# A change to a kernel

A Trainium2 kernel in raw Bass. Each change is traced through the code before it is run; then its result is given, and at the end why.

## The inputs

The reference program's inputs, by name, type and shape:

~~~text
x: float32 [512, 512]
src: int32 [16384]
dst: int32 [16384]
edge_attr_4: float32 [16384, 4]
edge_attr_8: float32 [16384, 8]
L0_gnn_W_q: float32 [512, 512]
L0_gnn_b_q: float32 [512]
L0_gnn_W_k: float32 [512, 512]
L0_gnn_b_k: float32 [512]
L0_gnn_W_v: float32 [512, 512]
L0_gnn_b_v: float32 [512]
L0_gnn_W_e: float32 [512, 512]
L0_gnn_b_e: float32 [512]
L0_gnn_W_o: float32 [512, 512]
L0_gnn_b_o: float32 [512]
L0_gnn_edge_emb: float32 [64]
L0_gnn_edge_attn: float32 [8, 64]
L0_gnn_ln_g: float32 [512]
L0_gnn_ln_b: float32 [512]
L0_mix_Wqkv: float32 [512, 1536]
L0_ffn_Wg: float32 [512, 8]
L0_ffn_bg: float32 [8]
L0_ffn_W1: float32 [8, 512, 1024]
L0_ffn_W3: float32 [8, 512, 1024]
L0_ffn_W2: float32 [8, 1024, 512]
L1_gnn_W: float32 [1024, 512]
L1_gnn_b: float32 [512]
L1_mix_W_qkv: float32 [512, 1536]
L1_mix_W_out: float32 [512, 512]
L1_mix_b_out: float32 [512]
L1_ffn_gate_w: float32 [8, 512]
L1_ffn_biases: float32 [8]
L1_ffn_w1: float32 [8, 512, 1024]
L1_ffn_w3: float32 [8, 512, 1024]
L1_ffn_w2: float32 [8, 1024, 512]
L1_ffn_sw1: float32 [512, 1024]
L1_ffn_sw3: float32 [512, 1024]
L1_ffn_sw2: float32 [1024, 512]
L2_gnn_Wq: float32 [512, 2048]
L2_gnn_bq: float32 [2048]
L2_gnn_Wk: float32 [512, 2048]
L2_gnn_bk: float32 [2048]
L2_gnn_Wv: float32 [512, 2048]
L2_gnn_bv: float32 [2048]
L2_gnn_Wskip: float32 [512, 2048]
L2_gnn_bskip: float32 [2048]
L2_gnn_Wlin: float32 [2048, 512]
L2_gnn_blin: float32 [512]
L2_gnn_gamma: float32 [512]
L2_gnn_beta: float32 [512]
L2_mix_qkv_w: float32 [1536, 512]
L2_mix_qkv_b: float32 [1536]
L2_mix_out_w: float32 [512, 512]
L2_mix_out_b: float32 [512]
L2_mix_ln_gamma: float32 [512]
L2_mix_ln_beta: float32 [512]
L2_ffn_w_gating: float32 [512, 16]
L2_ffn_w1: float32 [16, 512, 256]
L2_ffn_w2: float32 [16, 256, 512]
L3_gnn_W_up0: float32 [128, 128]
L3_gnn_W_up1: float32 [128, 128]
L3_gnn_W_mlp1: float32 [8, 64]
L3_gnn_W_mlp2: float32 [64, 64]
L3_gnn_W_mlp3: float32 [64, 64]
L3_gnn_W_mlp4: float32 [64, 512]
L3_gnn_W_out0: float32 [256, 128]
L3_gnn_W_out1: float32 [256, 128]
L3_mix_Wq: float32 [512, 512]
L3_mix_bq: float32 [512]
L3_mix_Wk: float32 [512, 512]
L3_mix_bk: float32 [512]
L3_mix_Wv: float32 [512, 512]
L3_mix_bv: float32 [512]
L3_mix_Wo: float32 [512, 512]
L3_mix_bo: float32 [512]
L3_mix_W1: float32 [512, 256]
L3_mix_b1: float32 [256]
L3_mix_W2: float32 [256, 512]
L3_mix_b2: float32 [512]
L3_mix_g1: float32 [512]
L3_mix_be1: float32 [512]
L3_mix_g2: float32 [512]
L3_mix_be2: float32 [512]
L3_ffn_input_patterns: float32 [256, 512]
L3_ffn_process_input_weights: float32 [1024, 256]
L3_ffn_process_values: float32 [1024, 256]
L3_ffn_output_input_weights: float32 [256, 256]
L3_ffn_output_patterns: float32 [256, 512]
~~~

## The kernel

This version passes the check below. Parts that the changes do not touch are left out, as marked.

~~~python
from contextlib import ExitStack
import numpy as np
import concourse.bass as bass
from concourse import mybir
P = 128
NODES = 512
DIM = 512
TILES = NODES // P
CHUNKS = DIM // P
EDGES = 16384
EDGE_TILES = EDGES // P
HEADS = 8
HEAD = DIM // HEADS
BANK = 512
SCRATCHES = 3
# ... lines 16 to 18 left out
F16 = mybir.dt.float16
I32 = mybir.dt.int32
# ... lines 21 to 27 left out
        self.engine, self.sem, self.count = engine, sem, 0
# ... lines 29 to 34 left out
        self.sem, self.value = sem, value
# ... lines 36 to 41 left out
        self.nc, self.stack = nc, stack
# ... lines 43 to 54 left out
    def sb(self, name, shape, dtype=F32):
        return self.stack.enter_context(self.nc.sbuf_tensor(name, shape, dtype))
# ... lines 57 to 65 left out
    def section(self, first, chunks=4, width=512):
        return self.wpool[:, first * 2048:first * 2048 + chunks * width].rearrange("p (c n) -> p c n", c=chunks)
    def bank(self, i):
        return self.psum[:, i, :]
class Stage:
    def __init__(self, core, name):
        self.core, self.name, self.sems = core, name, []
    def __enter__(self):
        core = self.core
# ... lines 75 to 79 left out
        self.block = self.opened.__enter__()
        return self
    def sem(self, name):
        s = self.core.nc.alloc_semaphore(name=f"{self.name}_{name}", num=self.numbers[len(self.sems)])
        self.sems.append(s)
        return s
# ... lines 86 to 89 left out
        self.core.used = [s.num for s in self.sems]
# ... lines 91 to 93 left out
def product(nc, core, out, pairs):
    n = len(pairs)
    for j, (left, right) in enumerate(pairs):
        if right is None:
            last = nc.tensor.transpose(out, left, core.ident[0:left.shape[0], 0:left.shape[0]])
        else:
            last = nc.tensor.matmul(out, left, right, start=(j == 0), stop=(j == n - 1))
    return last
def split_product(nc, out, pairs, start=True, stop=True):
    n = len(pairs)
    for j, ((left, left_low), (right, right_low)) in enumerate(pairs):
        nc.tensor.matmul(out, left, right, start=start and j == 0, stop=False)
        nc.tensor.matmul(out, left, right_low, start=False, stop=False)
        last = nc.tensor.matmul(out, left_low, right, start=False, stop=stop and j == n - 1)
    return last
class Tile:
    def __init__(self, parts, engine, loads=()):
        self.parts, self.engine, self.loads = parts, engine, loads
def products_stage(core, name, tiles, finish, issue=None, params=(), banks=8, ordered=False):
# ... lines 113 to 122 left out
            def _(sp):
                issue(sp)
        @st.block.tensor
        def _(pe):
            for t, tile in enumerate(tiles):
                for load in tile.loads:
                    load().wait(pe)
                if t >= banks:
                    pe.wait_ge(taken[tiles[t - banks].engine], place[t - banks] + 1)
                for rows, c0, c1, pairs in tile.parts:
                    last = product(nc, core, core.bank(t % banks)[0:rows, c0:c1], pairs)
                last.then_inc(filled, 1)
        if order["V"]:
            @st.block.vector
            def _(dve):
                for load in params:
                    load().wait(dve)
                for t in order["V"]:
                    dve.wait_ge(filled, t + 1)
                    if ordered and place[t] > 0:
                        dve.wait_ge(taken["V"], place[t])
                    finish(t, nc.vector, core.bank(t % banks), chain_v).then_inc(taken["V"], 1)
        if order["A"]:
            @st.block.scalar
            def _(act):
                for load in params:
                    load().wait(act)
                for t in order["A"]:
                    act.wait_ge(filled, t + 1)
                    finish(t, nc.scalar, core.bank(t % banks), chain_a).then_inc(taken["A"], 1)
def copy_out(nc, engine, out, in_):
    return nc.vector.tensor_copy(out, in_) if engine is nc.vector else nc.scalar.copy(out, in_)
def transpose_stage(core, name, dst, blocks):
    nc = core.nc
    tiles = [Tile([(P, i * P, (i + 1) * P, [(blocks(i, c), None)]) for i in range(TILES)], "VA"[c % 2])
             for c in range(CHUNKS)]
    products_stage(core, name, tiles, lambda t, e, ps, chain: copy_out(nc, e, dst[:, t, :], ps))
def rows_of(src):
    return lambda i, c: src[:, i, c * P:(c + 1) * P]
def norm_turn_stage(core, name, src, dst, dstT=None, scale=None, shift=None, add=None, issue=None, params=(), also=None):
    nc = core.nc
    stats, moments, deviation = core.stats, core.moments, core.deviation
    with Stage(core, name) as st:
        added, variance_ready, deviation_ready = st.sem("sum_ready"), st.sem("variance_ready"), st.sem("deviation_ready")
# ... lines 167 to 170 left out
            def _(sp):
                issue(sp)
        if add is not None:
            @st.block.gpsimd
            def _(pool):
                for i in range(TILES):
                    nc.gpsimd.tensor_tensor(src[:, i, :], src[:, i, :], add[:, i, :], ALU.add).then_inc(added, 1)
        @st.block.scalar
        def _(act):
            for i in range(TILES):
                act.wait_ge(variance_ready, i + 1)
                nc.scalar.activation(deviation[:, i, 1:2], deviation[:, i, 0:1], ACT.Sqrt).then_inc(deviation_ready, 1)
            for i in range(TILES if dstT is not None else 0):
                act.wait_ge(turned, i + 1)
                nc.scalar.copy(dstT[:, :, i * P:(i + 1) * P], core.bank(i).rearrange("p (c n) -> p c n", c=CHUNKS))
        @st.block.tensor
        def _(pe):
            for i in range(TILES if dstT is not None else 0):
                pe.wait_ge(normed, i + 1)
                product_of = [(core.bank(i)[:, c * P:(c + 1) * P], dst[:, i, c * P:(c + 1) * P]) for c in range(CHUNKS)]
                for out, block in product_of:
                    last = nc.tensor.transpose(out, block, core.ident[:])
                last.then_inc(turned, 1)
# ... lines 194 to 223 left out
def softmax_stage(core, name, units, width, scale=1.0, mask=None, weigh=None, normal=False, keep=None,
                  turned=None, values=None, per_value=1, finish=None, issue=None):
    nc = core.nc
    n, blocks = len(units), width // P
    scores, exps, sums, negmax = core.scores, core.exps, core.sums, core.negmax
# ... lines 229 to 238 left out
            def _(sp):
                issue(sp)
# ... lines 241 to 328 left out
        def _(sp):
            sp.dma_start(core.src_i[:], src_dram).then_inc(landed, 16)
            sp.dma_start(core.dst_i[:], dst_dram).then_inc(landed, 16)
            sp.dma_start(core.x[:], x_dram.rearrange("(i p) d -> p i d", p=P)).then_inc(x_landed, 16)
            sp.wait_ge(x_landed, 16)
        @st.block.gpsimd
        def _(pool):
            nc.gpsimd.memset(core.ident[:], 0.0).then_inc(made, 1)
            nc.gpsimd.memset(core.ones[:], 1.0)
            pool.wait_ge(made, 1)
            nc.gpsimd.affine_select(out=core.ident[:], in_=core.ident[:], compare_op=ALU.not_equal, fill=1.0, base=0,
                                    pattern=[[-1, P]], channel_multiplier=1)
            nc.gpsimd.iota(core.iota_i[:], [[1, NODES]], base=0, channel_multiplier=0).then_inc(made, 1)
        @st.block.vector
        def _(dve):
            dve.wait_ge(landed, 32)
            nc.vector.tensor_copy(core.src_f[:], core.src_i[:])
            nc.vector.tensor_copy(core.dst_f[:], core.dst_i[:])
            dve.wait_ge(made, 2)
            nc.vector.tensor_copy(core.iota[:], core.iota_i[:])
            nc.vector.tensor_copy(core.iota_half, core.iota_i[:])
# ... lines 350 to 390 left out
def weights(dram, cols=None):
    w = dram.rearrange("(c p) n -> p c n", p=P)
    return w if cols is None else w[:, :, cols[0]:cols[1]]
def linear_tiles(left, right, engines, loads=(), width=DIM):
# ... lines 395 to 397 left out
def turned_tiles(right, weight, engines, loads=(), first=0):
# ... lines 399 to 403 left out
    xn, xnT = core.xn, core.xnT
    with ExitStack() as local:
        core.open_pool(local, 11)
        def sb(name, shape, dtype=F32):
            return local.enter_context(nc.sbuf_tensor("g0_" + name, shape, dtype))
        part = [core.section(j) for j in range(11)]
        qT, kT, v, _, xe, mask = part[5:11]
        rows, cols = sb("rows", [P, 6, 512]), sb("cols", [P, 12])
# ... lines 412 to 454 left out
def store_stage(core, out_dram, src):
    nc = core.nc
    with Stage(core, "store") as st:
        stored = st.sem("output_stored")
        @st.block.sync
        def _(sp):
            sp.dma_start(out_dram.rearrange("(i p) d -> p i d", p=P), src[:]).then_inc(stored, 16)
            sp.wait_ge(stored, 16)
# ... lines 463 to 476 left out
        def bank(h):
            return core.bank(h).rearrange("p (c n) -> p c n", c=2)
        @st.block.gpsimd
        def _(pool):
            pool.wait_ge(tops_ready, 1)
            nc.gpsimd.partition_all_reduce(tops[:, 2:4], tops[:, 0:2], P, bass.bass_isa.ReduceOp.max).then_inc(tops_shared, 1)
# ... lines 483 to 560 left out
        def sb(name, shape, dtype=F32):
            return local.enter_context(nc.sbuf_tensor("m0_" + name, shape, dtype))
# ... lines 563 to 577 left out
            def _(sp):
                issue(sp)
# ... lines 580 to 586 left out
            def _(dve):
                for full, marks in ((qT, qlT), (kT, klT)):
                    pairs = full[:].rearrange("p c (n two) -> p c n two", two=2)
                    chain(nc.vector.tensor_tensor(marks[:], pairs[:, :, :, 0], pairs[:, :, :, 1], ALU.add))
                    chain(nc.vector.tensor_scalar(marks[:], marks[:], 0.5, None, ALU.mult))
# ... lines 592 to 633 left out
def linear_attention(core, name, q_turned, k_rows, v_rows, out, epsilon=0.0, factor=None):
# ... lines 635 to 637 left out
        def sb(n, shape):
            return local.enter_context(nc.sbuf_tensor(f"{name}_{n}", shape, F32))
# ... lines 640 to 666 left out
            def _(pe):
                for i in range(TILES):
                    rows = slice(i * P, (i + 1) * P)
                    for j in range(pairs):
                        last = product(nc, core, core.bank(2 * i)[:, j * P:(j + 1) * P], [(q_turned[:, j, rows], kv[:, j, :])])
                    for j in range(pairs if factor is None else 0):
                        last = product(nc, core, core.bank(2 * i + 1)[:, 2 * j:2 * j + 2], [(q_turned[:, j, rows], k_sum[:, j, :])])
                    last.then_inc(ready, 1)
# ... lines 675 to 690 left out
        def _(dve):
            for j, a in enumerate(x):
                nc.vector.tensor_scalar(scratch[j][:], a[:], 0.0, None, ALU.min).then_inc(clamped, 1)
            for j, a in enumerate(x):
                dve.wait_ge(exponed, j + 1)
                nc.vector.scalar_tensor_tensor(out=a[:], in0=a[:], scalar=0.0, in1=scratch[j][:], op0=ALU.max, op1=ALU.add)
        @st.block.scalar
        def _(act):
            for j in range(len(x)):
                act.wait_ge(clamped, j + 1)
                nc.scalar.activation(scratch[j][:], scratch[j][:], ACT.Exp).then_inc(exponed, 1)
# ... lines 702 to 707 left out
        rows = local.enter_context(nc.sbuf_tensor("m1_rows", [P, 1, 512], F32))
# ... lines 709 to 711 left out
            def _(sp):
                for j in range(3):
                    L[j] = core.load(sp, part[j], weights(w["m1_Wqkv"], (j * DIM, (j + 1) * DIM)))
                L[3] = core.load(sp, part[3], weights(w["m1_Wout"]))
                L["rows"] = core.load(sp, rows[:], w["m1_rows"].rearrange("(o r) n -> o r n", o=1).to_broadcast([P, 1, 512]))
# ... lines 717 to 733 left out
        rows = local.enter_context(nc.sbuf_tensor("m2_rows", [P, 5, 512], F32))
        cols = local.enter_context(nc.sbuf_tensor("m2_cols", [P, 4], F32))
# ... lines 736 to 764 left out
class Gate:
    def __init__(self, core, name, local, weight, bias, experts, columns, rule):
        def sb(n, shape, dtype=F32):
            return local.enter_context(core.nc.sbuf_tensor(f"{name}_{n}", shape, dtype))
        self.core, self.experts, self.rule, self.dram = core, experts, rule, (weight, bias)
        self.gate = sb("gate", [P, 4, columns])
        self.w_sb, self.b_sb = sb("weight", [P, 4, experts]), sb("bias", [P, experts])
        self.scores, self.biased = sb("scores", [P, 4, experts]), sb("biased", [P, 4, experts])
# ... lines 773 to 783 left out
        core, experts = self.core, self.experts
        self.bank = core.bank(bank)
# ... lines 786 to 797 left out
    def choose(self, dve):
        core, chain, gate, experts = self.core, self.chain, self.gate, self.experts
        nc = core.nc
        scores, biased, tops, tops_biased = self.scores, self.biased, self.tops, self.tops_biased
# ... lines 802 to 841 left out
def experts_stage(core, name, w1, w3, w2, gates, experts, raw, first_loads):
# ... lines 843 to 845 left out
    with ExitStack() as local, Stage(core, name) as st:
        def sb(n, shape, dtype=F32R):
            return local.enter_context(nc.sbuf_tensor(f"{name}_{n}", shape, dtype))
# ... lines 849 to 855 left out
        ready, silu_ready, h_ready = st.sem("products_ready"), st.sem("silu_ready"), st.sem("hidden_ready")
        h_rounded, h_split = st.sem("hidden_high_ready"), st.sem("hidden_split")
# ... lines 858 to 868 left out
        def piece_source(e, p):
            if p < 4:
                cols = slice((p // 2) * 512, (p // 2 + 1) * 512)
# ... lines 872 to 889 left out
        def _(pe):
            def one(e, b, last):
                for m in range(chunks):
                    if m >= 2:
                        pe.wait_ge(h_ready, chunks * e + m - 1)
                    for j in range(2):
# ... lines 896 to 899 left out
                        cols = slice((m % half) * P, (m % half + 1) * P)
# ... lines 901 to 966 left out
        def _(dve):
# ... lines 968 to 972 left out
            def one(e, b, last):
                for m in range(chunks):
# ... lines 975 to 978 left out
                    nc.vector.tensor_tensor(h_low[:, m, :], h[:, m % 2, :], h_high[:, m, :].bitcast(F32),
                                            ALU.subtract).then_inc(h_split, 1)
# ... lines 981 to 992 left out
            for c in range(CHUNKS):
                dve.wait_ge(x_rounded, c + 1)
                nc.vector.tensor_tensor(x_low[:, c, :], core.xnT[:, c, :], x_high[:, c, :].bitcast(F32),
                                        ALU.subtract).then_inc(x_split, 1)
# ... lines 997 to 999 left out
            over_experts(dve, one)
def layer0_ffn(core, w):
# ... lines 1002 to 1014 stand in the diff
L2_HIDDEN = 256
def capacity_gate_stage(core, weight, coefficient, place):
    nc = core.nc
    E = L2_EXPERTS
    with ExitStack() as local, Stage(core, "f2_gate") as st:
        def sb(n, shape, dtype=F32):
            return local.enter_context(nc.sbuf_tensor(f"f2g_{n}", shape, dtype))
        w_sb, raw, negmax, total = sb("weight", [P, 4, E]), sb("raw", [P, 4, E]), sb("negmax", [P, 4]), sb("total", [P, 4])
        tops, index, index_f = sb("tops", [P, 2, 4, 8]), sb("index", [P, 2, 4, 8], U32), sb("index_f", [P, 2, 4, 8])
        mask, position, kept = sb("mask", [P, 2, 4, E]), sb("position", [P, 2, 4, E]), sb("kept", [P, 2, 4, E])
        rest, share, before = sb("rest", [P, 4, E]), sb("share", [P, 2, 4]), sb("before", [P, P])
# ... lines 1026 to 1031 left out
        def _(sp):
            sp.dma_start(w_sb[:], weights(weight)).then_inc(landed, 16)
        @st.block.gpsimd
        def _(pool):
            nc.gpsimd.affine_select(out=before[:], in_=core.ones[:], compare_op=ALU.is_gt, fill=0.0, base=0,
                                    pattern=[[1, P]], channel_multiplier=-1).then_inc(before_ready, 1)
# ... lines 1038 to 1054 left out
        def _(act):
            act.wait_ge(maxima, 1)
            for i in range(TILES):
                last = nc.scalar.activation(raw[:, i, :], core.bank(0)[:, i * E:(i + 1) * E], ACT.Exp, bias=negmax[:, i:i + 1],
                                            accum_out=total[:, i:i + 1])
                last.then_inc(expd, 1)
# ... lines 1061 to 1101 left out
def layer2_ffn(core, w):
    nc = core.nc
    with ExitStack() as local:
        def sb(n, shape):
            return local.enter_context(nc.sbuf_tensor(f"f2_{n}", shape, F32))
# ... lines 1107 to 1113 left out
        W1 = [core.section(6 + b, 4, L2_HIDDEN) for b in range(2)]
        W2 = [core.section(8 + b, 2, DIM) for b in range(2)]
        pairs = L2_EXPERTS // 2
        L1, L2 = [], []
        def issue(sp):
# ... lines 1119 to 1125 stand in the diff
            combined, turned, entered = st.sem("combine_ready"), st.sem("combine_turned"), st.sem("inputs_ready")
            turn_copied, in_copied = st.sem("turned_copied"), st.sem("inputs_copied")
# ... lines 1128 to 1130 left out
            chained = st.sem("vector_chain")
            def load1(sp, e, b):
                sp.dma_start(W1[b], w["f2_W1"][bass.ds(e, 1)].rearrange("o (c p) n -> p (o c) n", p=P)).then_inc(landed1[b], 16)
            def load2(sp, e, b):
                sp.dma_start(W2[b], w["f2_W2"][bass.ds(e, 1)].rearrange("o (c p) n -> p (o c) n", p=P)).then_inc(landed2[b], 16)
            @st.block.sync
            def _(sp):
                with sp.Fori(1, pairs) as s:
                    for b in range(2):
                        sp.wait_ge(hid_ready, 2 * s + b - 1)
                        load1(sp, 2 * s + b, b)
                    for b in range(2):
                        sp.wait_ge(out_ready, 2 * s + b - 1)
                        load2(sp, 2 * s + b, b)
# ... lines 1145 to 1228 left out
def layer1_gnn(core, w):
    nc = core.nc
    with ExitStack() as local:
        core.open_pool(local, 3)
        sumT, W = core.section(0), core.section(1, 8, DIM)
        rows = local.enter_context(nc.sbuf_tensor("g1_rows", [P, 1, 512], F32))
# ... lines 1235 to 1263 left out
def layer2_gnn(core, w):
    nc = core.nc
    heads = 4
    with ExitStack() as local:
        core.open_pool(local, 12)
        def sb(name, shape):
            return local.enter_context(nc.sbuf_tensor("g2_" + name, shape, F32))
        rows, cols = sb("rows", [P, 7, 512]), sb("cols", [P, 48])
# ... lines 1272 to 1293 left out
        for n in range(heads):
# ... lines 1295 to 1301 left out
            products_stage(core, f"g2_qkv{n}",
                           turned_tiles(core.xnT, Wq, "A", [lambda: L["g2_Wq", n]]) + turned_tiles(core.xnT, Wk, "A", [lambda: L["g2_Wk", n]])
                           + linear_tiles(core.xnT, Wv, "V", [lambda: L["g2_Wv", n]]), finish,
                           params=[lambda: L["rows"], lambda: L["cols"]], issue=load_head(n, after_attention))
            softmax_stage(core, f"g2_attention{n}",
                          [[(qT[:, c, i * P:(i + 1) * P], kT[:, c, :]) for c in range(4)] for i in range(TILES)], NODES,
                          scale=DIM ** -0.5, mask=lambda u: mask[:, u, :], weigh=lambda u: core.edges_to[:, u, :],
# ... lines 1309 to 1324 left out
        norm_turn_stage(core, "g2_norm", v, core.branches, scale=rows[:, 5, :], shift=rows[:, 6, :])
MUL = 128
SILU_2MOM = 1.679177
GROUP = 4
BLOCKS = 8
def edges_stage(core, w, table, sums):
    nc = core.nc
    groups = EDGE_TILES // GROUP
    with ExitStack() as local, Stage(core, "g3_edges") as st:
# ... lines 1334 to 1342 stand in the diff
        raw = sb("messages", [P, 2, BLOCKS * MUL])
        high = [sb(f"messages_high_{b}", [P, GROUP, BLOCKS * MUL], F32R) for b in range(2)]
        low = [sb(f"messages_low_{b}", [P, GROUP, BLOCKS * MUL], F32R) for b in range(2)]
        hot = [sb(f"one_hots_{b}", [P, GROUP, NODES], F32R) for b in range(2)]
        params = st.sem("parameters_landed")
        feat_landed = [st.sem(f"features_landed_{b}") for b in range(2)]
        rows_landed = core.gather_sems
        attr_ready = st.sem("attributes_scaled")
        mlp_ready, mlp_made, tpw_ready = st.sem("mlp_products"), st.sem("mlp_silus"), st.sem("edge_weights_ready")
        t2_ready, vectors_ready, raw_ready = st.sem("w2_s0_ready"), st.sem("vector_a_ready"), st.sem("raw_messages_ready")
# ... lines 1353 to 1359 stand in the diff
        @st.block.sync
# ... lines 1361 to 1369 stand in the diff
                for b in range(2):
                    sp.wait_ge(mlp_ready, 3 * (2 * s + b) - 5)
                    features(2 * s + b, b)
        @st.block.gpsimd
        def _(pool):
            def gather(g, b, first):
                if not first:
                    pool.wait_ge(raw_ready, GROUP * g - GROUP)
                nc.gpsimd.tensor_copy(senders[:, b, :], core.src_i[:, bass.ds(GROUP * g, GROUP)])
                pool.drain()
                for j in range(GROUP):
# ... lines 1381 to 1408 stand in the diff
                    pe.wait_ge(message_ready, GROUP * g + GROUP)
                if half == 0 and not (first and r == 0):
                    pe.wait_ge(added, 4 * g + m + 1)
                out = core.bank(SUM_BANK if half == 0 else 4 + m)
                start, stop = (True, True) if half == 0 else (first, last)
                for j in range(GROUP):
                    for p, part in enumerate((high, low)):
                        done = nc.tensor.matmul(out, hot[b][:, j, m * P:(m + 1) * P],
                                                part[b][:, j, half * BANK:(half + 1) * BANK],
                                                start=start and j == 0 and p == 0, stop=stop and j == GROUP - 1 and p == 1,
# ... lines 1419 to 1424 left out
                    done.then_inc(group_read, 1)
            def group(g, b, use, sum_g, has_next=True, sum_first=False):
# ... lines 1427 to 1451 stand in the diff
            edge_weights(0, 1, first=True)
            group(0, 0, 1, None)
            group(1, 1, 2, 0, sum_first=True)
            with pe.Fori(1, groups // 2 - 1) as s:
                for b in range(2):
                    group(2 * s + b, b, s + 1 + b, 2 * s + b - 1)
            group(groups - 2, 0, groups // 2, groups - 3)
            group(groups - 1, 1, 0, groups - 2, has_next=False)
            for r in range(BLOCKS):
                add_up(groups - 1, r, 1, last=True)
        @st.block.scalar
        def _(act):
# ... lines 1464 to 1470 stand in the diff
                    last = nc.scalar.activation(raw[:, j % 2, (2 + 2 * m) * MUL:(3 + 2 * m) * MUL], t2[:, j % 2, :], ACT.Copy,
                                                scale=attr[:, bass.ds(4 * GROUP * g + 4 * j + m + 1, 1)])
                last.then_inc(vectors_ready, 1)
            def high_part(g, j, b, reused):
                if j == 0 and reused:
                    act.wait_ge(group_read, g - 1)
                act.wait_ge(vectors_ready, GROUP * g + j + 1)
                act.wait_ge(raw_ready, GROUP * g + j + 1)
# ... lines 1479 to 1493 stand in the diff
            act.wait_ge(attr_ready, 1)
            for n in range(3):
                hidden(0, n)
# ... lines 1497 to 1500 left out
            with act.Fori(1, groups // 2 - 1) as s:
# ... lines 1502 to 1506 left out
        def _(dve):
            def link(instruction, g, j, n):
                instruction.then_inc(chained, 1)
                dve.wait_ge(chained, (g * GROUP + j) * LINKS + n)
            def message(g, j, b, use):
                y = [attr[:, bass.ds(4 * GROUP * g + 4 * j + m, 1)] for m in range(4)]
                if j == 0:
                    dve.wait_ge(rows_landed[b], 16 * GROUP * use)
                dve.wait_ge(tpw_ready, GROUP * g + j + 1)
# ... lines 1516 to 1531 left out
            def low_part(g, j, b):
                dve.wait_ge(high_ready, GROUP * g + j + 1)
                nc.vector.tensor_scalar(hot[b][:, j, :], core.iota[:], core.dst_f[:, bass.ds(GROUP * g + j, 1)], None, ALU.is_equal)
                nc.vector.tensor_tensor(low[b][:, j, :], raw[:, j % 2, :], high[b][:, j, :].bitcast(F32),
                                        ALU.subtract).then_inc(message_ready, 1)
            def add(g, m):
                dve.wait_ge(summed, 4 * g + m + 1)
                if m == 0:
                    dve.wait_ge(added, 4 * g + 1)
                to = sums[:, m, 0:BANK]
                nc.vector.tensor_tensor(to, core.bank(SUM_BANK), to, ALU.add).then_inc(added, 1)
            def group(g, b, use, sum_g, has_next=True):
# ... lines 1544 to 1553 left out
                if sum_g is not None:
                    add(sum_g, 2)
                if has_next:
                    message(g + 1, 0, 1 - b, use[1])
                if sum_g is not None:
# ... lines 1559 to 1567 stand in the diff
            message(0, 0, 0, 1)
            message(0, 1, 0, 1)
            group(0, 0, (1, 1), None)
            group(1, 1, (1, 2), 0)
            with dve.Fori(1, groups // 2 - 1) as s:
                for b in range(2):
                    group(2 * s + b, b, (s + 1, s + 1 + b), 2 * s + b - 1)
            group(groups - 2, 0, (groups // 2, groups // 2), groups - 3)
# ... lines 1576 to 1581 left out
def layer3_gnn(core, w):
    nc = core.nc
    with ExitStack() as local:
        core.open_pool(local, 4)
        def sb(name, shape):
            return local.enter_context(nc.sbuf_tensor("g3_" + name, shape, F32))
        Wup, Wout = sb("Wup", [P, 2 * MUL]), sb("Wout", [P, 2, 2 * MUL])
        upT, up = core.section(2), core.section(3)
        sums = core.section(0, 4, BLOCKS * MUL)
# ... lines 1591 to 1606 left out
            def _(sp):
                sp.dma_start(table.rearrange("(i p) d -> p i d", p=P), up).then_inc(stored, 16)
                sp.wait_ge(stored, 16)
# ... lines 1610 to 1614 left out
        scale = 1.0 / (16.0 * 10.0)
# ... lines 1616 to 1625 left out
def flow_stage(core, q, k, v, kse, tmp, factor):
    nc = core.nc
    with ExitStack() as local, Stage(core, "m3_flow") as st:
        sink_in, source_out, sink, source = (local.enter_context(nc.sbuf_tensor(f"m3f_{n}", [P, 4, HEADS], F32))
                                             for n in ("sink_in", "source_out", "sink", "source"))
        total = local.enter_context(nc.sbuf_tensor("m3f_total", [P, HEADS], F32))
# ... lines 1632 to 1639 left out
        def _(act):
            nc.scalar.activation(q, q, ACT.Sigmoid).then_inc(sigmoids, 1)
            nc.scalar.activation(k, k, ACT.Sigmoid).then_inc(sigmoids, 1)
            act.wait_ge(clipped, 1)
            nc.scalar.activation(sink[:], sink[:], ACT.Sigmoid).then_inc(expd, 1)
            nc.scalar.activation(source[:], source[:], ACT.Exp).then_inc(expd, 1)
# ... lines 1646 to 1686 left out
def layer3_mixer(core, w):
    nc = core.nc
    with ExitStack() as local:
        core.open_pool(local, 12)
        part = [core.section(j) for j in range(12)]
        Wq, Wk, Wv, Wo, W1, q, k, v, s0, s1 = part[0:10]
        W1, W2 = core.section(4, 4, 256), core.section(10, 2, DIM)
        core.branch_tmp = part[11]
        rows = local.enter_context(nc.sbuf_tensor("m3_rows", [P, 9, 512], F32))
        cols = local.enter_context(nc.sbuf_tensor("m3_cols", [P, 2], F32))
# ... lines 1697 to 1709 left out
        products_stage(core, "m3_qkv",
# ... lines 1711 to 1713 left out
                       params=[lambda: L["rows"]])
# ... lines 1715 to 1725 left out
        products_stage(core, "m3_up", turned_tiles(s1, W1, "A", [lambda: L["W1"]]),
                       lambda t, e, ps, chain: nc.scalar.activation(uT[:, t, :], ps, ACT.Gelu, bias=cols[:, t:t + 1]),
                       params=[lambda: L["cols"]])
# ... lines 1729 to 1735 left out
def top_stage(core, acts, work, weights_out):
    nc = core.nc
    taken = -1.0e30
    with ExitStack() as local, Stage(core, "f3_top") as st:
        best, negmax, total = (local.enter_context(nc.sbuf_tensor(f"f3_{n}", [P, 4, s], F32))
# ... lines 1741 to 1745 left out
        def _(act):
            for i in range(TILES):
                act.wait_ge(maxima, i + 1)
                nc.scalar.activation(weights_out[:, i, :], acts[:, i, :], ACT.Exp, bias=negmax[:, i, :]).then_inc(expd, 1)
        @st.block.vector
        def _(dve):
            for r in range(TOP // 8):
                src = acts if r == 0 else work
                for i in range(TILES):
                    if r > 0:
                        dve.wait_ge(replaced, (r - 1) * TILES + i + 1)
                    nc.vector.max(best[:, i, :], src[:, i, :]).then_inc(found, 1)
                for i in range(TILES):
                    dve.wait_ge(found, r * TILES + i + 1)
                    if r == 0:
                        nc.vector.tensor_scalar(negmax[:, i, :], best[:, i, 0:1], -1.0, None, ALU.mult).then_inc(maxima, 1)
                    nc.vector.match_replace(work[:, i, :], best[:, i, :], src[:, i, :], taken).then_inc(replaced, 1)
# ... lines 1763 to 1770 left out
def layer3_ffn(core, w):
    nc = core.nc
    with ExitStack() as local:
        core.open_pool(local, 12)
        inT = core.section(0, 2, NODES)
        acts, work, attention = core.section(1, 4, PROCESS), core.section(3, 4, PROCESS), core.section(5, 4, PROCESS)
        attentionT = core.section(1, 8, NODES)
        ip, pw = core.section(7, 4, 256), core.section(8, 2, PROCESS)
        pv, ow, op = core.section(9, 8, 256), core.section(10, 2, 256), core.section(11, 2, DIM)
        aggT = core.section(3, 2, NODES)
        outT = core.section(4, 2, NODES)
        L = {}
# ... lines 1783 to 1789 stand in the diff
                       [Tile([(P, 0, 512, [(inT[:, c, i * P:(i + 1) * P], pw[:, c, n * 512:(n + 1) * 512]) for c in range(2)])], "A",
                             [lambda: L["pw"]]) for i in range(TILES) for n in range(2)],
# ... lines 1792 to 1799 left out
                       lambda t, e, ps, chain: nc.scalar.activation(outT[:, t, :], ps, ACT.Gelu))
        products_stage(core, "f3_patterns", linear_tiles(outT, op, "V", [lambda: L["op"]]),
# ... lines 1802 to 1835 stand in the diff
    return np.concatenate([np.reshape(v, (-1, DIM)) for v in vectors], axis=0)
def layout(a):
    g = a.__getitem__
    emb = np.concatenate([g("L0_gnn_edge_emb")] * HEADS)
    w = {
        "x": g("x"),
        "src": np.reshape(g("src"), (EDGE_TILES, P)).T, "dst": np.reshape(g("dst"), (EDGE_TILES, P)).T,
# ... lines 1843 to 1868 left out
        "g3_mlp4": g("L3_gnn_W_mlp4"),
# ... lines 1870 to 1874 left out
        "f3_ip": g("L3_ffn_input_patterns").T, "f3_pw": g("L3_ffn_process_input_weights").T,
        "f3_pv": g("L3_ffn_process_values"), "f3_ow": g("L3_ffn_output_input_weights").T,
# ... lines 1877 to 1883 stand in the diff
    arrays = layout({name: np.asarray(v) for name, v in inputs.items()})
# ... lines 1885 to 1890 stand in the diff
~~~

## The check

Each version is built for the chip and then run in the instruction-level simulator with its race detector on. The run must end, and the outputs must be finite and agree with the reference within bounds. A version can fail by a data race, a semaphore race, a deadlock, NaN or inf, wrong values, a read of memory that it has not written, or a refusal by the build. The simulator fills memory that was never written with NaN and refuses most reads of bytes that still belong to an earlier tile. The race detector takes semaphore waits and drains, with what follows from them, as order. Queue order serves between TensorE's matmuls and transposes, except in the row-tile case below; on another engine it does not order a compute instruction's write after an earlier compute instruction's read, whatever the distance. It also counts as data races, when nothing orders them, two engines on one PSUM bank and 32-partition quadrant, reads included; two matmuls from different row tiles of one tiling mode into one bank and quadrant; and two Pool instructions in which different Q7 cores both read or both write the same 16 partitions, the cores being counted from each operand's start partition. A wait on an engine's compute instruction covers its earlier compute instructions. Most reads of SBUF or PSUM bytes last written under another tensor's name are refused, padding included.

## Change 1, to the kernel above

~~~diff
--- before.py
+++ after.py
@@ -1002,13 +1002,13 @@
     with ExitStack() as local:
         gates = Gate(core, "f0_gate", local, w["f0_Wg"], w["f0_bg"], 8, 8, "softmax")
         raw, first_loads, issue = first_pieces(core, "f0", local, w["f0_W1"], w["f0_W3"], gates)
-        prepare(core, "f0", issue, add=core.branches)
+        prepare(core, "f0", issue, add=core.added)
         experts_stage(core, "f0_experts", w["f0_W1"], w["f0_W3"], w["f0_W2"], gates, 8, raw, first_loads)
 def layer1_ffn(core, w):
     with ExitStack() as local:
         gates = Gate(core, "f1_gate", local, w["f1_Wg"], w["f1_bg"], 8, 9, "sigmoid")
         raw, first_loads, issue = first_pieces(core, "f1", local, w["f1_W1"], w["f1_W3"], gates)
-        prepare(core, "f1", issue, add=core.branches)
+        prepare(core, "f1", issue, add=core.added)
         experts_stage(core, "f1_experts", w["f1_W1"], w["f1_W3"], w["f1_W2"], gates, 9, raw, first_loads)
 CAPACITY = 128
 L2_EXPERTS = 16
@@ -1119,7 +1119,7 @@
             for b in range(2):
                 L1.append(core.load(sp, W1[b], w["f2_W1"][b:b + 1].rearrange("o (c p) n -> p (o c) n", p=P)))
                 L2.append(core.load(sp, W2[b], w["f2_W2"][b:b + 1].rearrange("o (c p) n -> p (o c) n", p=P)))
-        prepare(core, "f2", issue, add=core.branches)
+        prepare(core, "f2", issue, add=core.added)
         capacity_gate_stage(core, w["f2_Wg"], coefficient, place)
         with Stage(core, "f2_experts") as st:
             landed1, landed2 = [st.sem(f"w1_landed_{b}") for b in range(2)], [st.sem(f"w2_landed_{b}") for b in range(2)]
@@ -1334,9 +1334,13 @@
         def sb(n, shape, dtype=F32):
             return local.enter_context(nc.sbuf_tensor("g3e_" + n, shape, dtype))
         attr = sb("attributes", [P, 4 * EDGE_TILES])
-        W1, W2, W3, W4 = sb("mlp1", [8, 64]), sb("mlp2", [64, P]), sb("mlp3", [64, P]), sb("mlp4", [64, 4 * MUL])
+        W1 = sb("mlp1", [8, P])
+        W_high = [sb(f"mlp{n + 2}_high", [P, width], F32R) for n, width in enumerate((P, P, 4 * MUL))]
+        W_low = [sb(f"mlp{n + 2}_low", [64, width], F32R) for n, width in enumerate((P, P, 4 * MUL))]
+        W_raw = [core.exps[:, 0, 0:P], core.exps[:, 1, 0:P], core.scores[:, 2, :]]
         feat = sb("features", [8, 2, GROUP * P])
-        hid = core.exps[0:64]
+        hid = core.exps
+        hid_parts = sb("hidden_parts", [P, 3, GROUP * P], F32R)
         senders = sb("senders", [P, 2, GROUP], I32)
         t2, dot = (core.scores[:, j, 0:2 * MUL].rearrange("p (b u) -> p b u", b=2) for j in range(2))
         gathered = [core.section(2 + b, GROUP, 4 * MUL) for b in range(2)]
@@ -1353,7 +1357,8 @@
         high_ready, message_ready = st.sem("high_parts_ready"), st.sem("messages_ready")
         summed, added, kept = st.sem("group_summed"), st.sem("sums_added"), st.sem("kept_sums_ready")
         group_read = st.sem("group_read")
-        chained, padded = st.sem("vector_chain"), st.sem("weights_padded")
+        chained, weights_split = st.sem("vector_chain"), st.sem("weights_split")
+        silu_ready, hid_rounded = st.sem("silus_ready"), st.sem("hidden_high_ready")
         LINKS = 3
         MLP_BANK, SUM_BANK = 0, 1
         tpw_bank = lambda j: core.bank(2 + j % 2)
@@ -1361,9 +1366,14 @@
         def _(sp):
             def features(g, b):
                 sp.dma_start(feat[:, b, :], w["g3_feat"][:, bass.ds(g * GROUP * P, GROUP * P)]).then_inc(feat_landed[b], 16)
-            for dst, name in ((attr, "g3_attr"), (W1, "g3_mlp1"), (W2, "g3_mlp2"), (W3, "g3_mlp3"), (W4, "g3_mlp4")):
-                src = w[name].rearrange("p t m -> p (t m)") if name == "g3_attr" else w[name]
-                sp.dma_start(dst[:, 0:src.shape[1]], src).then_inc(params, 16)
+            for cols in (slice(0, 64), slice(64, P)):
+                sp.dma_start(W1[:, cols], w["g3_mlp1"]).then_inc(params, 16)
+                for rows in (slice(0, 64), slice(64, P)):
+                    for n in range(2):
+                        sp.dma_start(W_raw[n][rows, cols], w[f"g3_mlp{n + 2}"]).then_inc(params, 16)
+            for rows in (slice(0, 64), slice(64, P)):
+                sp.dma_start(W_raw[2][rows], w["g3_mlp4"]).then_inc(params, 16)
+            sp.dma_start(attr[:], w["g3_attr"].rearrange("p t m -> p (t m)")).then_inc(params, 16)
             features(0, 0)
             features(1, 1)
             with sp.Fori(1, groups // 2) as s:
@@ -1381,28 +1391,46 @@
                     nc.gpsimd.indirect_dma_start(
                         out=gathered[b][:, j, :], out_offset=None, in_=table,
                         in_offset=bass.IndirectOffsetOnAxis(ap=senders[:, b, j:j + 1].bitcast(U32), axis=0)).then_inc(rows_landed[b], 16)
+            def low_hidden(g, b, use):
+                pool.wait_ge(rows_landed[b], 16 * GROUP * use)
+                for n in range(3):
+                    pool.wait_ge(hid_rounded, 3 * g + n + 1)
+                    nc.gpsimd.tensor_tensor(hid_parts[64:P, n, :], hid[64:P, n, :], hid_parts[64:P, n, :].bitcast(F32),
+                                            ALU.subtract).then_inc(mlp_made, 1)
+                pool.wait_ge(mlp_made, 3 * g + 3)
             gather(0, 0, True)
+            low_hidden(0, 0, 1)
             gather(1, 1, True)
-            with pool.Fori(1, groups // 2) as s:
+            with pool.Fori(0, groups // 2 - 1) as s:
                 for b in range(2):
-                    gather(2 * s + b, b, False)
+                    low_hidden(2 * s + b + 1, 1 - b, s + 1 + b)
+                    gather(2 * s + b + 2, b, False)
+            low_hidden(groups - 1, 1, groups // 2)
         @st.block.tensor
         def _(pe):
-            hidden_weights = (W1, W2, W3)
+            def hidden_product(out, n, cols, transposed):
+                first = (W_high[n - 1][:], hid_parts[:, n - 1, cols])
+                second = (W_low[n - 1][:], hid_parts[0:64, n - 1, cols])
+                for j, (weight, hidden) in enumerate((first, second)):
+                    left, right = (hidden, weight) if transposed else (weight, hidden)
+                    last = nc.tensor.matmul(out, left, right, start=j == 0, stop=j == 1)
+                return last
             def layer(g, b, n, use):
                 if n == 0:
                     pe.wait_ge(feat_landed[b], 16 * use)
                 else:
                     pe.wait_ge(mlp_made, 3 * g + n)
-                right = feat[:, b, :] if n == 0 else hid[:, n - 1, :]
-                product(nc, core, core.bank(MLP_BANK)[0:hidden_weights[n].shape[1], :],
-                        [(hidden_weights[n][:], right)]).then_inc(mlp_ready, 1)
+                if n == 0:
+                    last = product(nc, core, core.bank(MLP_BANK), [(W1[:], feat[:, b, :])])
+                else:
+                    last = hidden_product(core.bank(MLP_BANK), n, slice(0, GROUP * P), False)
+                last.then_inc(mlp_ready, 1)
             def edge_weights(g, j, first=False):
                 if j == 0:
                     pe.wait_ge(mlp_made, 3 * g + 3)
                 if not first:
                     pe.wait_ge(raw_ready, GROUP * g + j - 1)
-                product(nc, core, tpw_bank(j), [(hid[:, 2, j * P:(j + 1) * P], W4[:])]).then_inc(tpw_ready, 1)
+                hidden_product(tpw_bank(j), 3, slice(j * P, (j + 1) * P), True).then_inc(tpw_ready, 1)
             def add_up(g, r, b, first=False, last=False):
                 m, half = r // 2, r % 2
                 if r == 0:
@@ -1427,25 +1455,23 @@
                 def between(*products):
                     for r in products if sum_g is not None else ():
                         add_up(sum_g, r, 1 - b, first=sum_first)
+                if has_next:
+                    layer(g + 1, 1 - b, 0, use)
                 edge_weights(g, 2)
                 between(0)
                 edge_weights(g, 3)
                 between(1)
                 if has_next:
-                    layer(g + 1, 1 - b, 0, use)
-                between(2)
-                if has_next:
                     layer(g + 1, 1 - b, 1, use)
-                between(3, 4)
+                between(2, 3)
                 if has_next:
                     layer(g + 1, 1 - b, 2, use)
-                between(5)
+                between(4, 5)
                 if has_next:
                     edge_weights(g + 1, 0)
                     edge_weights(g + 1, 1)
                 between(6, 7)
-            pe.wait_ge(params, 80)
-            pe.wait_ge(padded, 2)
+            pe.wait_ge(weights_split, 6)
             for n in range(3):
                 layer(0, 0, n, 1)
             edge_weights(0, 0, first=True)
@@ -1464,7 +1490,9 @@
             def hidden(g, n):
                 act.wait_ge(mlp_ready, 3 * g + n + 1)
                 scale = 8 ** -0.5 if n == 0 else SILU_2MOM / 8
-                nc.scalar.activation(hid[:, n, :], core.bank(MLP_BANK)[0:64, :], ACT.Silu, scale=scale).then_inc(mlp_made, 1)
+                nc.scalar.activation(hid[:, n, :], core.bank(MLP_BANK), ACT.Silu, scale=scale).then_inc(silu_ready, 1)
+                act.wait_ge(silu_ready, 3 * g + n + 1)
+                nc.scalar.copy(hid_parts[:, n, :], hid[:, n, :]).then_inc(hid_rounded, 1)
             def vectors(g, j):
                 act.wait_ge(t2_ready, GROUP * g + j + 1)
                 for m in range(3):
@@ -1479,15 +1507,16 @@
                 nc.scalar.copy(high[b][:, j, :], raw[:, j % 2, :]).then_inc(high_ready, 1)
             def group(g, b, reused=True, has_next=True):
                 high_part(g, 0, b, reused)
+                if has_next:
+                    hidden(g + 1, 0)
                 high_part(g, 1, b, reused)
                 vectors(g, 2)
                 high_part(g, 2, b, reused)
                 if has_next:
-                    hidden(g + 1, 0)
+                    hidden(g + 1, 1)
                 vectors(g, 3)
                 high_part(g, 3, b, reused)
                 if has_next:
-                    hidden(g + 1, 1)
                     hidden(g + 1, 2)
                     vectors(g + 1, 0)
                     vectors(g + 1, 1)
@@ -1559,9 +1588,12 @@
                     add(sum_g, 3)
                 if has_next:
                     message(g + 1, 1, 1 - b, use[1])
-            nc.vector.memset(W2[:, 64:P], 0.0).then_inc(padded, 1)
-            nc.vector.memset(W3[:, 64:P], 0.0).then_inc(padded, 1)
-            dve.wait_ge(params, 80)
+            dve.wait_ge(params, 16 * 13)
+            for n in range(3):
+                nc.vector.tensor_copy(W_high[n][:], W_raw[n]).then_inc(weights_split, 1)
+            dve.wait_ge(weights_split, 3)
+            for n in range(3):
+                nc.vector.tensor_tensor(W_low[n][:], W_raw[n][0:64], W_high[n][0:64].bitcast(F32), ALU.subtract).then_inc(weights_split, 1)
             nc.vector.tensor_scalar(attr[:], attr[:], SILU_2MOM / 8, None, ALU.mult).then_inc(attr_ready, 1)
             dve.wait_ge(attr_ready, 1)
             nc.vector.memset(sums[:], 0.0).then_inc(added, 1)
@@ -1783,7 +1815,7 @@
         def issue(sp):
             for name, dst in (("ip", ip), ("pw", pw), ("pv", pv), ("ow", ow), ("op", op)):
                 L[name] = core.load(sp, dst, weights(w["f3_" + name]))
-        prepare(core, "f3", issue, add=core.branches)
+        prepare(core, "f3", issue, add=core.added)
         products_stage(core, "f3_in", turned_tiles(core.xnT, ip, "A", [lambda: L["ip"]]),
                        lambda t, e, ps, chain: nc.scalar.activation(inT[:, t, :], ps, ACT.Gelu))
         products_stage(core, "f3_process",
@@ -1802,34 +1834,27 @@
                        lambda t, e, ps, chain: nc.vector.tensor_tensor(core.x[:, t, :], ps, core.x[:, t, :], ALU.add))
 def prepare(core, name, issue=None, add=None, also=None):
     norm_turn_stage(core, name + "_norm", core.x, core.xn, core.xnT, add=add, issue=issue, also=also)
-def run_layers(core, w):
+def run_layers(core, w, only):
     for layer in range(4):
-        GNN[layer](core, w)
-        MIXER[layer](core, w)
-        FFN[layer](core, w)
+        if only is None or only[1] == str(layer):
+            if only is None or only[0] == "g":
+                GNN[layer](core, w)
+            if only is None or only[0] == "m":
+                if only is not None:
+                    prepare(core, f"l{layer}a")
+                    clear_stage(core, core.branches)
+                MIXER[layer](core, w)
+            if only is None or only[0] == "f":
+                FFN[layer](core, w)
+def clear_stage(core, dst):
+    nc = core.nc
+    with Stage(core, "clear") as st:
+        @st.block.vector
+        def _(dve):
+            nc.vector.memset(dst[:], 0.0)
 GNN = [layer0_gnn, layer1_gnn, layer2_gnn, layer3_gnn]
 MIXER = [layer0_mixer, layer1_mixer, layer2_mixer, layer3_mixer]
 FFN = [layer0_ffn, layer1_ffn, layer2_ffn, layer3_ffn]
-def build(nc, w, out_dram):
-    with ExitStack() as stack:
-        core = Core(nc, stack)
-        sb = core.sb
-        core.x, core.xn, core.xnT = (sb(n, [P, 4, 512]) for n in ("x", "xn", "xnT"))
-        core.branches = sb("branches", [P, 4, 512])
-        core.edges_to, core.edges_from = sb("edges_to", [P, 4, 512]), sb("edges_from", [P, 4, 512])
-        core.ident, core.ones, core.iota = sb("ident", [P, P]), sb("ones", [P, P]), sb("iota", [P, NODES])
-        core.src_i, core.dst_i = sb("src_i", [P, EDGE_TILES], I32), sb("dst_i", [P, EDGE_TILES], I32)
-        core.src_f, core.dst_f = sb("src_f", [P, EDGE_TILES]), sb("dst_f", [P, EDGE_TILES])
-        core.stats, core.moments, core.deviation = sb("stats", [P, 4, 6]), sb("moments", [P, 4, 2]), sb("deviation", [P, 4, 3])
-        core.scores, core.exps = (sb(n, [P, SCRATCHES, 512]) for n in ("scores", "exps"))
-        core.iota_half = core.exps[:, 0, 0:NODES // 2].bitcast(F16)
-        core.iota_i = core.scores[:, 0, :].bitcast(I32)
-        core.sums, core.negmax = sb("sums", [P, 32]), sb("negmax", [P, 32])
-        setup_stage(core, w["src"], w["dst"], w["x"])
-        adjacency_stage(core)
-        transpose_stage(core, "edges_from", core.edges_from, rows_of(core.edges_to))
-        run_layers(core, w)
-        store_stage(core, out_dram, core.x)
 def columns(*vectors):
     return np.concatenate([np.reshape(v, (-1, P)).T for v in vectors], axis=1)
 def row_pack(*vectors):
@@ -1877,7 +1902,7 @@
         "f3_op": g("L3_ffn_output_patterns"),
     }
     return {name: np.ascontiguousarray(v) for name, v in w.items()}
-def kernel(**inputs):
+def kernel(only=None, **inputs):
     import concourse.bacc as bacc
     from concourse.bass_utils import run_bass_kernel_spmd
     nc = bacc.Bacc("TRN2", target_bir_lowering=False, num_devices=1)
@@ -1885,6 +1910,29 @@
     w = {name: nc.dram_tensor("in_" + name, v.shape, mybir.dt.from_np(v.dtype), kind="ExternalInput").ap()
          for name, v in arrays.items()}
     out = nc.dram_tensor("out", (NODES, DIM), F32, kind="ExternalOutput").ap()
-    build(nc, w, out)
+    build(nc, w, out, only)
+    if only is not None:
+        return nc, {"in_" + name: v for name, v in arrays.items()}
     r = run_bass_kernel_spmd(nc, [{"in_" + name: v for name, v in arrays.items()}], core_ids=[0])
     return r.results[0]["out"]
+def build(nc, w, out_dram, only=None):
+    with ExitStack() as stack:
+        core = Core(nc, stack)
+        sb = core.sb
+        core.x, core.xn, core.xnT = (sb(n, [P, 4, 512]) for n in ("x", "xn", "xnT"))
+        core.branches = sb("branches", [P, 4, 512])
+        core.edges_to, core.edges_from = sb("edges_to", [P, 4, 512]), sb("edges_from", [P, 4, 512])
+        core.ident, core.ones, core.iota = sb("ident", [P, P]), sb("ones", [P, P]), sb("iota", [P, NODES])
+        core.src_i, core.dst_i = sb("src_i", [P, EDGE_TILES], I32), sb("dst_i", [P, EDGE_TILES], I32)
+        core.src_f, core.dst_f = sb("src_f", [P, EDGE_TILES]), sb("dst_f", [P, EDGE_TILES])
+        core.stats, core.moments, core.deviation = sb("stats", [P, 4, 6]), sb("moments", [P, 4, 2]), sb("deviation", [P, 4, 3])
+        core.scores, core.exps = (sb(n, [P, SCRATCHES, 512]) for n in ("scores", "exps"))
+        core.iota_half = core.exps[:, 0, 0:NODES // 2].bitcast(F16)
+        core.iota_i = core.scores[:, 0, :].bitcast(I32)
+        core.sums, core.negmax = sb("sums", [P, 32]), sb("negmax", [P, 32])
+        core.added = core.branches if only is None else None
+        setup_stage(core, w["src"], w["dst"], w["x"])
+        adjacency_stage(core)
+        transpose_stage(core, "edges_from", core.edges_from, rows_of(core.edges_to))
+        run_layers(core, w, only)
+        store_stage(core, out_dram, core.branches if only is not None and only[0] != "f" else core.x)
~~~

### Trace

**Step 1. Inventory.**
- f0/f1/f2/f3: `add=core.branches` becomes `core.added`.
- g3 tensors: `W1` is [8,128]; new F32R `W_high[3]`, `W_low[3]` and `hid_parts`; `W_raw` lies in `exps` slots 0 and 1 and `scores` slot 2; `hid` is all 128 partitions of `exps`.
- Semaphores: `padded` goes; `weights_split`, `silu_ready`, `hid_rounded` come.
- SP: parameter loads in halves.
- Pool: `low_hidden` is new, now increments `mlp_made`; the loop shifts.
- PE: `hidden_product`; `layer(g+1,·)` moves earlier; waits on `weights_split`.
- ACT: `hidden` gains a rounding copy; `hidden(g+1,0/1)` moves earlier.
- DVE: two memsets go, six split instructions come.
- `run_layers`, `clear_stage`, `kernel`, `build`: an `only` option.

**Step 2. The `only` path.** With `only=None`, `core.added = core.branches` is set before `setup_stage` and `run_layers`. Every layer runs, `clear_stage` does not, and the stored tensor is `core.x`. `build` is a module function defined before `kernel` is called. The checked run is unchanged here.

**Step 3. Does it fit?** Bytes per partition.
- Core: six [4,512] tensors 49152; ident, ones, iota 3072; src/dst 2048; stats, moments, deviation 176; scores and exps 12288; sums and negmax 256. Sum 66992.
- Layer: pool 4 × 8192 = 32768; Wup and Wout 3072.
- Stage: attr 2048, feat 4096, senders 32, raw 8192, high 32768, low 32768, hot 16384. Sum 96288.
- New form: W1 512, W_high 3072, W_low 3072, hid_parts 6144. Sum 12800 (before: 3328).

The total is 211920. The Trainium skill's SBUF page gives about 208 KiB usable on trn2, about 212,800 bytes, so about 900 bytes remain. Rounding `deviation` to 64 adds 16. Tensors in left-out lines of `Core` or `layer3_gnn` cannot be added. On the printed lines it fits, narrowly.

**Step 4. Parameter count.** Per column half: one W1 load and 2 × 2 loads of W_raw[0..1], so 5; two halves give 10. The mlp4 loads add 2, attr adds 1: 13. `dve.wait_ge(params, 16 * 13)` is the full count. The four 64 × 64 blocks fill `W_raw[n]` [128,128], and the two row halves fill the [128,512] one. No unwritten byte is read.

**Step 5. Split weights.** Three `tensor_copy` raise `weights_split` to 3, DVE waits for 3, and three subtractions raise it to 6. PE's `wait_ge(weights_split, 6)` also covers W1, since DVE had waited on params. ACT overwrites `exps` slot 0 only after `mlp_ready`, which follows that PE wait. `t2` and `dot` use scores slots 0 and 1; DVE's later wait on `attr_ready` covers its reads of slot 2 before anything in `message`.

**Step 6. Algebra.** Duplicated columns make both halves of `hid` equal. `hid_parts` holds high in 0:64 and, after Pool, hid − high in 64:128. The first product, K=128 with duplicated rows, is W_high·(high+low). The second, K=64, is W_low·high. The low·low term is dropped, as in `split_product`. Indices: layer 1 takes W_high[0] with slot 0, layer 2 takes [1] and slot 1, edge weights take [2] and slot 2. M is 128 and N is 512 in each: one bank. `start` is set on j=0 only, and both cover the same output. Operands are F32R on both sides, written as F32R by ACT, Pool and DVE. Both row tiles start at row 0, in different tiling sizes, so no pair is two row tiles of one mode.

**Step 7. ACT and Pool on one group.** Silu increments `silu_ready`; ACT waits for 3g+n+1 before the copy reads `hid`. Pool waits `hid_rounded` 3g+n+1, then rewrites 64:128 and increments `mlp_made`. PE waits `mlp_made` 3g+n for layer n and 3g+3 for edge weights. All operands are in SBUF, which suits Pool.

**Step 8. Reuse in the next group.** Can ACT overwrite `hid[:,0]` while Pool reads the old one? `hidden(g+1,0)` needs PE's `layer(g+1,0)`, whose own wait is only on features. In PE order, though, `edge_weights(g,0)` with `mlp_made >= 3g+3` stands before it (for g=0, `edge_weights(0,0,first=True)`). All Pool work of group g is therefore finished, as is ACT's read of MLP_BANK. Slot 0 of `hid_parts` was last read by layer(g,1), slot 1 by layer(g,2), slot 2 by edge_weights(g,0..3); the first two precede layer(g+1,0), and the last precede layer(g+1,2) and its `mlp_ready`. The waits close each reuse.

**Step 9. Pool cores.** `tensor_copy(senders…)` spans 0:128, while `low_hidden` starts at 64, so different cores touch 64:128. The skill's GPSIMD page says consecutive Pool instructions are no barrier. After the copy stands `pool.drain()`; the gathers are covered by `wait_ge(rows_landed[b], 16*GROUP*use)`; leaving `low_hidden` there is `wait_ge(mlp_made, 3*g+3)`. Within it the three instructions share one mapping.

**Step 10. Pool loop counts.** groups = 32, so s runs 0..14. s=0: low(1, buffer 1, use 1), gather(2,0), low(2, buffer 0, use 2), gather(3,1). s=7: low(15,1,8), gather(16,0), low(16,0,9), gather(17,1). s=14: low(29,1,15), gather(30,0), low(30,0,16), gather(31,1). Then low(31,1,16). Every group occurs once, each buffer's use number is right, and gather(g) waits raw_ready 4g−4, all messages of g−2 included (4(g−1)).

**Step 11. Can the new orders deadlock?** `low_hidden(g+1)` stands behind gather(g+1), which needs raw_ready 4g, the messages of g−1; their edge weights are early in PE group(g−1). ACT's `hidden(g+1,0)` before `high_part(g,1)` needs PE's start of group g. Before that PE needs add_up(g−2,6), with `added` 4(g−2)+4, met by add(g−2,2), which precedes message(g,0) on DVE. Nothing there needs high_part(g,1). `hidden(g+1,1)` before `vectors(g,3)` needs PE past edge_weights(g,3), raw_ready 4g+2, which is message(g,1), and add_up(g−1,0), whose message_ready 4g belongs to the previous group and whose `added` 4(g−1)+1 comes from add(g−2,3) there. `hidden(g+1,2)` needs add_up(g−1,2), hence add(g−1,0); the old order required even add(g−1,1) by that point. The start of DVE's group is left out, yet the demand on it shrank.

**Step 12. Features.** `features(g,b)` waits mlp_ready 3g−5 = 3(g−2)+1, the layer 0 that read this buffer. In the loop, layer(2s+1, 1, 0) has use s+1 and layer(2s+2, 0, 0) has use s+2, both right.

**Step 13. Weighing.** No printed line shows a fault. The riskiest access is ACT's rewrite of `hid` and `hid_parts` across groups, closed by `pe.wait_ge(mlp_made, 3 * g + 3)` ahead of the next layer 0. The largest remaining risk is space, with about 1 KiB left and some lines unseen. The forecast is a pass.

Verdict before the run: it passes the check (chance of passing: 80 in 100).

### Result

The version passed the check.

## Why change 1 passed

A near version failed with a data race:

~~~text
RaceCondition: Serialization hazard (Pool instruction with Q7 core 4 reading SBUF partitions 64-79 then Pool instruction with Q7 core 0 reading SBUF partitions 64-79): the earlier instruction completes at semaphore $165 >= 64 and engine Pool has only waited for $165 >= 0 when the current instruction issues; two Q7 cores both reading, or both writing, the same 16 SBUF partitions at the same time can corrupt data and hang the Pool engine (seen on trn2 hardware). Make the Pool engine wait for the earlier instruction's completion before it issues the current one.
Earlier instruction:
[cut]
~~~

From that version to this one (the hunks that bear on the fault; 3 others are left out):

~~~diff
--- before.py
+++ after.py
@@ -1392,17 +1392,19 @@
                         out=gathered[b][:, j, :], out_offset=None, in_=table,
                         in_offset=bass.IndirectOffsetOnAxis(ap=senders[:, b, j:j + 1].bitcast(U32), axis=0)).then_inc(rows_landed[b], 16)
-            def low_hidden(g):
+            def low_hidden(g, b, use):
+                pool.wait_ge(rows_landed[b], 16 * GROUP * use)
                 for n in range(3):
                     pool.wait_ge(hid_rounded, 3 * g + n + 1)
                     nc.gpsimd.tensor_tensor(hid_parts[64:P, n, :], hid[64:P, n, :], hid_parts[64:P, n, :].bitcast(F32),
                                             ALU.subtract).then_inc(mlp_made, 1)
+                pool.wait_ge(mlp_made, 3 * g + 3)
             gather(0, 0, True)
+            low_hidden(0, 0, 1)
             gather(1, 1, True)
-            low_hidden(0)
             with pool.Fori(0, groups // 2 - 1) as s:
                 for b in range(2):
-                    low_hidden(2 * s + b + 1)
+                    low_hidden(2 * s + b + 1, 1 - b, s + 1 + b)
                     gather(2 * s + b + 2, b, False)
-            low_hidden(groups - 1)
+            low_hidden(groups - 1, 1, groups // 2)
         @st.block.tensor
         def _(pe):
~~~

The weakest place is Pool. Each `gather` starts at partition 0, while `low_hidden` starts at `64:P`. Q7 cores are counted from the operand's start, so core 4 of the first and core 0 of the second both read partitions 64-79. That rule is stated in the check, and the message's core numbers agree with it.

The near version ran `low_hidden(0)` after `gather(0, 0, True)` and `gather(1, 1, True)` with no `wait_ge` on `rows_landed`. Its message says the earlier instruction completes at `$165 >= 64` and Pool has waited only for 0. 64 is 16 * GROUP with GROUP = 4, so the pair is likely the fourth `indirect_dma_start` of a first gather, reading `senders`, and the first subtraction.

`pool.wait_ge(rows_landed[b], 16 * GROUP * use)` orders each gather before the `low_hidden` that follows it, and `low_hidden(0, 0, 1)` now stands before `gather(1, 1, True)`. Only one gather stands between successive `low_hidden` calls, and each call names that gather: group 1 has buffer 1, use 1; group 2 has buffer 0, use 2; group 31 has buffer 1, use 16.

The other direction, a subtraction followed by the next `tensor_copy(senders...)` over all partitions, is held by `pool.wait_ge(mlp_made, 3 * g + 3)`. A version without that wait alone was not run.

On a chip. No chip run of this version is shown, and a pass in the simulator leaves that open.

The trace in hindsight. Step 9 decided it: it names both start partitions, the `rows_landed` wait for the gathers and the `mlp_made` wait for the way back. Step 10 gives the right use counts. The recount agrees: 13 loads, 32 groups, 211920 bytes on the printed lines. Step 3 left unseen tensors open and step 11 the left-out start of DVE's group; the pass settles that the build found space and that the simulated run ended. Step 13 ranked the rewrite of `hid` above the Pool pair, although the near version broke at the pair.

To carry over. When Pool compute on `64:P` is put among Pool work that starts at partition 0, check each pair, neighbouring or not, in both directions for a completion wait or an explicit drain, and that a wait's count names the last such instruction issued.
